# A change to a kernel

A Trainium2 kernel in Tile for eight cores. Each change is traced through the code before it is run; then its result is given, and at the end why.

## The inputs

From the reference program:

~~~python
kernel_name = 'mk_xattn_ffn_d1_seqx_r4_236a9b'
~~~

The reference program's inputs, by name, type and shape, before any split over the cores:

~~~text
x: bfloat16 [2, 1024, 256]
ctx_1024: bfloat16 [2, 154, 256]
L0_xattn_Wq: bfloat16 [256, 256]
L0_xattn_Wkv: bfloat16 [256, 512]
L0_xattn_Wout: bfloat16 [256, 256]
L0_xattn_bout: bfloat16 [256]
L0_ffn_Wg: bfloat16 [256, 8]
L0_ffn_W1: bfloat16 [8, 256, 512]
L0_ffn_W2: bfloat16 [8, 512, 256]
~~~

## The kernel

This version passes the check below.

~~~python
import numpy as np
import concourse.bass as bass
from concourse import mybir
from concourse.replica_groups import PhysicalAddress, get_dma_mask_from_physical, logical_to_physical_core_id
BF = mybir.dt.bfloat16
F32 = mybir.dt.float32
F16 = mybir.dt.float16
ALU = mybir.AluOpType
ACTF = mybir.ActivationFunctionType
AX = mybir.AxisListType
RG = [list(range(8))]
def input_shard_spec():
    return {
        "ctx_1024": ("core_a", None, None),
        "L0_xattn_Wq": (None, ("core_b", "hbm")),
    }
def _consts():
    p = np.arange(128)
    f = np.zeros((128, 260), np.float32)
    f[:, 0:128] = np.eye(128)
    for r in range(4):
        f[:, 128 + 32 * r:160 + 32 * r] = np.arange(32) / 32.0 - (0, 1, 33, 1057)[r]
    f[p, 256 + p // 32] = 1.0
    b = np.zeros((128, 565), np.float32)
    tri = BIG * (p[:, None] <= p[None, :])
    b[:, 0:128] = np.eye(128)
    b[:, 128:256] = tri
    b[:, 256:282] = BIG
    b[:, 282:308] = tri[:, 0:26]
    b[:, 308:436] = 1.0
    b[:, 436:564] = -1e30 * (p[:, None] < p[None, :])
    b[16::32, 564] = KROW
    return f, b
NC, NX = 154, 1024
HQ = 512
BIG = 1e38
KROW = 64.0
SAFE = 64.0
OCT = 22
def kernel(tc, ins, outs):
    nc = tc.nc
    import ml_dtypes
    cf, cb = _consts()
    x, ctx = ins["x"], ins["ctx_1024"]
    Wq, Wkv, Wout, bout = ins["L0_xattn_Wq"], ins["L0_xattn_Wkv"], ins["L0_xattn_Wout"], ins["L0_xattn_bout"]
    Wg, W1, W2 = ins["L0_ffn_Wg"], ins["L0_ffn_W1"], ins["L0_ffn_W2"]
    out = outs[0]
    cf_d = nc.inline_tensor(cf, name="cf_d")
    cb_d = nc.inline_tensor(cb.astype(ml_dtypes.bfloat16), name="cb_d")
    ci_d = nc.inline_tensor(np.eye(128).astype(np.float16), name="ci_d")
    PE, ACT, DVE = mybir.EngineType.PE, mybir.EngineType.Activation, mybir.EngineType.DVE
    with tc.sbuf_pool(name="w", bufs=1) as wp, tc.sbuf_pool(name="wk", bufs=2) as wk, \
            tc.psum_pool(name="ps", bufs=1) as pp:
        pid_s = nc.sync.partition_id()
        nc.scalar.preload_act_table_set("natural_log_exp_and_others")
        cbt = wp.tile([128, 565], BF, name="cbt")
        identh = wp.tile([128, 128], F16, name="identh")
        cx = wp.tile([77, 2, 256], BF, name="cx")
        wq0 = wp.tile([128, 2, 64], BF, name="wq0")
        wkv0 = wp.tile([128, 2, 2, 64], BF, name="wkv0")
        xb = wp.tile([128, 8, 256], BF, name="xb")
        nc.scalar.dma_start(out=cx[:], in_=ctx[0].rearrange("(j p) d -> p j d", p=77))
        nc.scalar.dma_start(out=cbt[:], in_=cb_d[:, :])
        nc.scalar.dma_start(out=identh[:], in_=ci_d[:, :])
        nc.scalar.dma_start(out=wq0[:], in_=Wq.rearrange("(c p) n -> p c n", p=128))
        won = wp.tile([128, 2, 256], BF, name="won")
        nc.scalar.dma_start(out=won[:], in_=Wout.rearrange("(c p) n -> p c n", p=128))
        wgb = wp.tile([128, 2, 8], BF, name="wgb")
        nc.scalar.dma_start(out=wgb[:], in_=Wg.rearrange("(c p) n -> p c n", p=128))
        goff = (pid_s % 4) * 64
        for t0, t1 in ((0, 2), (2, 4), (4, 8)):
            nc.sync.dma_start(
                out=xb[:, t0:t1, :],
                in_=x[bass.ds(pid_s // 4, 1), 128 * t0:128 * t1, :].rearrange("o (t p) d -> p (o t) d", p=128))
            if t1 == 4:
                for s_ in range(2):
                    nc.sync.dma_start(out=wkv0[:, :, s_, :],
                                      in_=Wkv[:, bass.ds(goff + 256 * s_, 64)].rearrange("(c p) n -> p c n", p=128))
        ident = cbt[:, 0:128]
        tri = cbt[:, 128:256]
        ones32 = cbt[:, 308:340]
        mask2 = cbt[:, 128:308]
        woT = wp.tile([128, 2, 4, 4, 32], BF, name="woT")
        krow = wp.tile([128, 1], F32, name="krow")
        nc.gpsimd.tensor_copy(krow[:], cbt[:, 564:565])
        wqp = wp.tile([128, 2, 4, 32], F16, name="wqp")
        wkp = wp.tile([128, 2, 4, 32], F16, name="wkp")
        wv = wp.tile([128, 2, 64], F16, name="wv")
        va = wp.tile([128, 10, 4, 32], F16, name="va")
        qz = wp.tile([128, 4, NX], F16, name="qz")
        nc.gpsimd.memset(wqp[:].rearrange("p c h d -> p (c h d)").bitcast(F32), 0.0)
        nc.gpsimd.memset(wkp[:].rearrange("p c h d -> p (c h d)").bitcast(F32), 0.0)
        nc.gpsimd.memset(qz[:].rearrange("p h n -> p (h n)").bitcast(F32)[:, 0:1024], 0.0)
        nc.gpsimd.tensor_copy(wqp[:, :, :, 0:16], wq0[:].rearrange("p c (h d) -> p c h d", h=4))
        nc.gpsimd.tensor_copy(wkp[:, :, :, 0:16], wkv0[:, :, 0, :].rearrange("p c (h d) -> p c h d", h=4))
        nc.gpsimd.tensor_copy(wv[:], wkv0[:, :, 1, :])
        nc.gpsimd.memset(woT[:].rearrange("p c g h d -> p (c g h d)").bitcast(F32), 0.0)
        nc.gpsimd.memset(va[:].rearrange("p c h d -> p (c h d)").bitcast(F32), 0.0)
        nc.gpsimd.memset(qz[:].rearrange("p h n -> p (h n)").bitcast(F32)[:, 1024:2048], 0.0)
        cft = wp.tile([128, 260], F32, name="cft")
        nc.sync.dma_start(out=cft[:], in_=cf_d[:, :])
        identf = cft[:, 0:128]
        wop0 = wp.tile([128, 4, 256], BF, name="wop0")
        wop = wp.tile([128, 4, 264], F16, name="wop")
        nc.gpsimd.memset(wop0[:].rearrange("p g n -> p (g n)").bitcast(F32), 0.0)
        wo_v = Wout.rearrange("(g h d) n -> h d g n", g=4, h=4)
        for h in range(4):
            nc.sync.dma_start(out=wop0[32 * h:32 * h + 16, :, :], in_=wo_v[h])
        bo = wp.tile([128, 256], BF, name="bo")
        nc.sync.dma_start(out=bo[:], in_=bout.rearrange("(o n) -> o n", o=1).broadcast_to([128, 256]))
        xr = wp.tile([128, 2, 256], BF, name="xr")
        for H in range(2):
            for b in range(2):
                nc.sync.dma_start(out=xr[64 * b:64 * b + 64, H, :],
                                  in_=x[b, bass.ds(pid_s * 64 + 512 * H, 64), :])
        w1t = wp.tile([128, 8, 2, 512], BF, name="w1t")
        w2t = wp.tile([128, 8, 4, 256], BF, name="w2t")
        for e in range(0, 8, 2):
            nc.sync.dma_start(out=w1t[:, e:e + 2], in_=W1[e:e + 2].rearrange("e (c p) n -> p e c n", p=128))
        for e in range(0, 8, 2):
            nc.sync.dma_start(out=w2t[:, e:e + 2], in_=W2[e:e + 2].rearrange("e (c p) n -> p e c n", p=128))
        catT = wp.tile([128, 2, NC + NX], F16, name="catT")
        kT = wp.tile([128, 1280], F16, name="kT")
        st = wp.tile([128, 8, 6], F32, name="st")
        mv = wp.tile([128, 8, 2], F32, name="mv")
        rs = wp.tile([128, 8], F32, name="rs")
        xn = wp.tile([128, 8, 256], F16, name="xn")
        epst = wp.tile([128, 1], F32, name="epst")
        xrb = wp.tile([128, 2, 256], F32, name="xrb")
        x1 = wp.tile([128, 2, 256], F32, name="x1")
        xtT = wp.tile([128, 2, 2, 128], BF, name="xtT")
        pr = wp.tile([128, 8, 2], F32, name="pr")
        pf = wp.tile([128, 8, 2], F32, name="pf")
        pwr = wp.tile([128, 8], F32, name="pwr")
        rvo = [wp.tile([128, 7, 256], BF, name=f"rvo{tt}") for tt in range(2)]
        for tt in range(2):
            nc.gpsimd.memset(rvo[tt][:].rearrange("p r d -> p (r d)").bitcast(F32), 0.0)
        nc.gpsimd.memset(pwr[:, 0:8], -0.5)
        ones16 = wp.tile([128, 128], F16, name="ones16")
        wgs = wp.tile([128, 2, 2, 8], F16, name="wgs")
        xrl = wp.tile([128, 2, 8], F32, name="xrl")
        nc.gpsimd.tensor_copy(wop[:, :, 0:256], wop0[:])
        nc.gpsimd.tensor_copy(ones16[:], cbt[:, 308:436])
        for H in range(2):
            nc.gpsimd.tensor_tensor(out=xrb[:, H, :], in0=xr[:, H, :], in1=bo[:], op=ALU.add)
        def coll(o, i, **kw):
            with tc.collective(replica_groups=RG, shared_outs=[o], sems=1) as cc:
                (r,) = cc.sems
                inc = cc.remote_dma_broadcast_einops(o, i, remote_sem=r, **kw)
                cc.wait_inc(r, inc, acquire=[o])
        def mtile(name, shape=(128, 512), dt=F32):
            return pp.tile(list(shape), dt, name=name, tag="m", bufs=2)
        def stats(t):
            nc.vector.bn_stats(out=st[:, t, :], in_=xb[:, t, :])
            nc.vector.bn_aggr(out=mv[:, t, :], in_=st[:, t, :])
        def rstd(sl):
            nc.scalar.activation(out=rs[:, sl], in_=mv[:, sl, 1], func=ACTF.Ln, bias=epst[:])
            nc.scalar.activation(out=rs[:, sl], in_=rs[:, sl], func=ACTF.Exp, scale=-0.5)
        def norm(t):
            nc.vector.tensor_scalar(out=xn[:, t, :], in0=xb[:, t, :], scalar1=mv[:, t, 0:1], scalar2=rs[:, t:t + 1],
                                    op0=ALU.subtract, op1=ALU.mult)
        def trans(t, copy):
            pt = mtile("ptx", (128, 2, 2, 128), F16)
            for u in range(2):
                for kc in range(2):
                    nc.tensor.transpose(out=pt[:, kc, u, :], in_=xn[:, t + u, 128 * kc:128 * kc + 128], identity=identh[:])
            copy(out=catT[:, :, NC + 128 * t:NC + 128 * t + 256].rearrange("p c (u k) -> p c u k", u=2), in_=pt[:])
        def proj(w, c0, n, name):
            ps = mtile(name)
            for kc in range(2):
                nc.tensor.matmul(ps[:, 0:n], lhsT=w[:, kc].rearrange("p h d -> p (h d)"),
                                 rhs=catT[:, kc, c0:c0 + n], start=kc == 0, stop=kc == 1)
            return ps
        def vproj(c0, c1):
            ps = mtile("vps")
            for c in range(c0, c1):
                n = min(128, NC + NX - 128 * c)
                for kc in range(2):
                    nc.tensor.matmul(ps[0:n, 64 * (c - c0):64 * (c - c0) + 64], lhsT=catT[:, kc, 128 * c:128 * c + n],
                                     rhs=wv[:, kc, :], start=kc == 0, stop=kc == 1)
            n = min(128, NC + NX - 128 * (c1 - 1))
            nc.vector.tensor_copy(va[0:n, c0:c1, :, 0:16],
                                  ps[0:n, 0:64 * (c1 - c0)].rearrange("p (t h d) -> p t h d", t=c1 - c0, h=4))
        def vcopy(out, in_):
            nc.vector.tensor_copy(out, in_)
        groups = []
        ORDER = [[0, 3, 1, 4, 2], [0, 1, 6, 2, 7, 3, 8, 5, 4]]
        FULL = [[0, 1], [0, 1, 2]]
        for H in range(2):
            q0 = HQ * H
            last = 4 * H + 4
            for ci, c in enumerate(ORDER[H]):
                off = max(0, 128 * (c - 1) - 26 - q0)
                for hp in range(2):
                    groups.append(dict(H=H, c=c, off=off, hp=hp, extra=c == last, n=HQ - off, stop=ci == len(ORDER[H]) - 1))
        Sps, Pt, acc = {}, {}, {}
        def emit_S(k, s=None):
            g = groups[k]
            if s is None:
                s = pp.tile([128, 2, 512], F32, name="s", tag="s", bufs=2)
            Sps[k] = s
            q0 = HQ * g["H"]
            full = g["c"] in FULL[g["H"]]
            parts = [(g["c"], 0, g["n"])]
            if g["extra"]:
                parts.append((g["c"] + 1, 154, 26))
            for c, p0, n in parts:
                for i in range(2):
                    h = g["hp"] + 2 * i
                    r = slice(0, 128) if full else slice(64 * i, 64 * i + 64)
                    nc.tensor.matmul(s[:, i, p0:p0 + n], lhsT=kT[r, 128 * c:128 * c + 128],
                                     rhs=qz[r, h, q0 + HQ - n:q0 + HQ], start=True, stop=True,
                                     tile_position=None if full else (64 * i, 0))
        def emit_exp(k):
            g = groups[k]
            if g["hp"] == 0 and k not in Pt:
                Pt[k] = wk.tile([128, 4, 512], BF, name="P", tag="P", bufs=5)
            P = Pt[k - g["hp"]]
            n = 180 if g["extra"] else g["n"]
            nc.scalar.activation(out=P[:, g["hp"]:4:2, 0:n], in_=Sps[k][:, :, 0:n], func=ACTF.Exp)
            if g["hp"] == 1:
                d = 128 * (g["c"] - 1) - 26 - HQ * g["H"]
                if g["extra"]:
                    nc.vector.tensor_tensor(out=P[:, :, 0:180], in0=P[:, :, 0:180],
                                            in1=mask2.unsqueeze(1).broadcast_to([128, 4, 180]), op=ALU.min)
                elif d >= 0:
                    nc.vector.tensor_tensor(out=P[:, :, 0:128], in0=P[:, :, 0:128],
                                            in1=tri.unsqueeze(1).broadcast_to([128, 4, 128]), op=ALU.min)
                elif d == -26:
                    nc.vector.tensor_tensor(out=P[:, :, 0:102], in0=P[:, :, 0:102],
                                            in1=tri[:, 26:128].unsqueeze(1).broadcast_to([128, 4, 102]), op=ALU.min)
        pvs, sms = {}, {}
        def emit_pv(k):
            g = groups[k]
            H, c, off = g["H"], g["c"], g["off"]
            P = Pt[k - 1]
            if c == 0 and H not in pvs:
                pvs[H] = pp.tile([128, 512], F32, name="pv", tag="pv", bufs=1)
                sms[H] = pp.tile([128, 512], F32, name="sm", tag="sm", bufs=1)
            parts = [(c, off, 0, HQ - off)]
            if g["extra"]:
                parts.append((c + 1, HQ - 26, 154, 26))
            for cc_, o, p0, n in parts:
                for h in range(4):
                    nc.tensor.matmul(pvs[H][32 * h:32 * h + 32, o:o + n], lhsT=va[:, cc_, h, :],
                                     rhs=P[:, h, p0:p0 + n], start=c == 0, stop=g["stop"], tile_position=(0, 32 * h))
        def emit_sum(k):
            g = groups[k]
            H, c, off = g["H"], g["c"], g["off"]
            P = Pt[k - 1]
            parts = [(off, 0, HQ - off)]
            if g["extra"]:
                parts.append((HQ - 26, 154, 26))
            for o, p0, n in parts:
                for h in range(4):
                    nc.tensor.matmul(sms[H][32 * h:32 * h + 32, o:o + n], lhsT=ones32, rhs=P[:, h, p0:p0 + n],
                                     start=c == 0, stop=g["stop"], tile_position=(0, 32 * h))
        oTs, recs, rvs = {}, {}, {}
        def norm_out(H, cuts):
            oTs[H] = oT = wk.tile([128, 512], F16, name="oT", tag="oT", bufs=2)
            rec = wk.tile([128, 512], F32, name="rec", tag="rec", bufs=2)
            for a, b in cuts:
                nc.scalar.activation(out=rec[:, a:b], in_=sms[H][:, a:b], func=ACTF.Ln)
            for a, b in cuts:
                nc.scalar.activation(out=rec[:, a:b], in_=rec[:, a:b], func=ACTF.Exp, scale=-1.0)
            for a, b in cuts:
                nc.vector.tensor_tensor(out=oT[:, a:b], in0=pvs[H][:, a:b], in1=rec[:, a:b], op=ALU.mult)
        def exchange(H):
            rv = wp.tile([128, 8, 64], F16, name=f"rv{H}")
            rvs[H] = rv
            coll(rv[:], oTs[H][:].rearrange("p (s f) -> p s f", s=8), rearrange="R p S f -> S p R f")
        D = {}
        def router_weights1():
            cs = mtile("cs")
            for kc in range(2):
                nc.tensor.matmul(cs[:, 0:8], lhsT=onesb, rhs=wgb[:, kc, :], start=kc == 0, stop=kc == 1)
            wgc = wp.tile([128, 2, 8], F32, name="wgc")
            for kc in range(2):
                nc.vector.scalar_tensor_tensor(out=wgc[:, kc, :], in0=cs[:, 0:8], scalar=-1.0 / 256, in1=wgb[:, kc, :],
                                               op0=ALU.mult, op1=ALU.add)
            nc.vector.tensor_copy(wgs[:, :, 0, :], wgc[:])
            nc.vector.tensor_tensor(out=wgs[:, :, 1, :], in0=wgc[:], in1=wgs[:, :, 0, :], op=ALU.subtract)
            tp = mtile("wot", (128, 2, 256), BF)
            for kc in range(2):
                for c in range(2):
                    nc.tensor.transpose(out=tp[:, kc, 128 * c:128 * c + 128], in_=won[:, c, 128 * kc:128 * kc + 128], identity=ident)
            nc.vector.tensor_copy(woT[:, :, :, :, 0:16], tp[:].rearrange("p c (g h d) -> p c g h d", g=4, h=4))
        def router_weights2():
            ww = mtile("ww")
            for g in range(4):
                for kc in range(2):
                    nc.tensor.matmul(ww[:, 16 * g:16 * g + 16], lhsT=woT[:, kc, g].rearrange("p h d -> p (h d)"),
                                     rhs=wgs[:, kc].rearrange("p s e -> p (s e)"), start=kc == 0, stop=kc == 1)
            wws = wp.tile([128, 4, 2, 8], F32, name="wws")
            nc.vector.tensor_copy(wws[:], ww[:, 0:64].rearrange("p (g s e) -> p g s e", g=4, s=2))
            nc.vector.tensor_tensor(out=wop[:, :, 256:264], in0=wws[:, :, 0, :], in1=wws[:, :, 1, :], op=ALU.add)
        def router_residual1():
            xrT = wp.tile([128, 3, 2, 128], BF, name="xrT")
            tp = mtile("xrt", (128, 3, 2, 128), BF)
            for j, src in enumerate((xr[:, 0, :], xr[:, 1, :], bo[:])):
                for kc in range(2):
                    nc.tensor.transpose(out=tp[:, j, kc, :], in_=src[:, 128 * kc:128 * kc + 128], identity=ident)
            nc.vector.tensor_copy(xrT[:], tp[:])
            D["xrT"] = xrT
        def router_residual2():
            xrT = D["xrT"]
            lp = mtile("xrl")
            for H in range(2):
                for i, j in enumerate((H, 2)):
                    for kc in range(2):
                        nc.tensor.matmul(lp[:, 16 * H:16 * H + 16], lhsT=xrT[:, j, kc, :], rhs=wgs[:, kc].rearrange("p s e -> p (s e)"),
                                         start=i + kc == 0, stop=i + kc == 2)
            xl = wp.tile([128, 2, 2, 8], F32, name="xl")
            nc.vector.tensor_copy(xl[:], lp[:, 0:32].rearrange("p (h s e) -> p h s e", h=2, s=2))
            nc.vector.tensor_tensor(out=xrl[:], in0=xl[:, :, 0, :], in1=xl[:, :, 1, :], op=ALU.add)
        def post1(H):
            y = mtile("y")
            for g in range(4):
                for b in range(2):
                    nc.tensor.matmul(y[64 * b:64 * b + 64, 0:264], lhsT=rvs[H][:, 4 * b + g, :], rhs=wop[:, g, :],
                                     start=g == 0, stop=g == 3, tile_position=(0, 64 * b))
            nc.vector.tensor_tensor(out=x1[:, H, :], in0=y[:, 0:256], in1=xrb[:, H, :], op=ALU.add)
            st2 = wk.tile([128, 6], F32, name="st2", tag="st2")
            mv2 = wk.tile([128, 2], F32, name="mv2", tag="mv2")
            ve = wk.tile([128, 1], F32, name="ve", tag="ve")
            nc.vector.bn_stats(out=st2[:], in_=x1[:, H, :])
            nc.vector.bn_aggr(out=mv2[:], in_=st2[:])
            nc.vector.tensor_scalar(out=ve[:], in0=mv2[:, 1:2], scalar1=1e-5, scalar2=None, op0=ALU.add)
            rs2 = wk.tile([128, 1], F32, name="rs2", tag="rs2")
            nc.gpsimd.tensor_tensor(out=rs2[:], in0=ve[:], in1=pwr[:, 0:1], op=ALU.pow)
            lg = wk.tile([128, 8], F32, name="lg", tag="lg")
            nc.vector.tensor_tensor(out=lg[:], in0=y[:, 256:264], in1=xrl[:, H, :], op=ALU.add)
            mx = wk.tile([128, 1], F32, name="mx", tag="mx")
            nc.vector.tensor_reduce(out=mx[:], in_=lg[:], op=ALU.max, axis=AX.X)
            nc.vector.tensor_scalar(out=lg[:], in0=lg[:], scalar1=mx[:], scalar2=0.5, op0=ALU.subtract, op1=ALU.mult)
            D["mv2", H], D["lg", H], D["rs2", H] = mv2, lg, rs2
        def post2(H):
            lg, rs2 = D["lg", H], D["rs2", H]
            ex = wk.tile([128, 8], F32, name="ex", tag="ex")
            se = wk.tile([128, 1], F32, name="se", tag="se")
            D["ex", H], D["se", H] = ex, se
            if H == 0:
                nc.scalar.activation(out=lg[:], in_=lg[:], func=ACTF.Exp, scale=rs2[:])
                nc.vector.scalar_tensor_tensor(out=ex[:], in0=lg[:], scalar=1.0, in1=lg[:], op0=ALU.mult, op1=ALU.mult, accum_out=se[:])
                return
            th = wk.tile([128, 8], F32, name="th", tag="th")
            nc.scalar.activation(out=th[:], in_=lg[:], func=ACTF.Tanh, scale=rs2[:])
            dn = wk.tile([128, 8], F32, name="dn", tag="dn")
            nc.vector.tensor_scalar(out=dn[:], in0=th[:], scalar1=-1.0, scalar2=1.0, op0=ALU.mult, op1=ALU.add)
            nc.vector.tensor_scalar(out=th[:], in0=th[:], scalar1=1.0, scalar2=0.0, op0=ALU.add, op1=ALU.max)
            nc.vector.reciprocal(out=dn[:], in_=dn[:])
            nc.vector.scalar_tensor_tensor(out=ex[:], in0=th[:], scalar=1.0, in1=dn[:], op0=ALU.mult, op1=ALU.mult, accum_out=se[:])
        def post3(H):
            ex, se = D["ex", H], D["se", H]
            nc.vector.reciprocal(out=se[:], in_=se[:])
            nc.vector.tensor_scalar(out=pr[:, :, H], in0=ex[:], scalar1=se[:], scalar2=2.0**-OCT, op0=ALU.mult, op1=ALU.max)
            nc.vector.tensor_scalar(out=pf[:, :, H], in0=pr[:, :, H].bitcast(mybir.dt.int32), scalar1=2.0**-23 / (OCT + 1),
                                    scalar2=-(127.0 - OCT) / (OCT + 1), op0=ALU.mult, op1=ALU.add)
        def post3b(H):
            xt = wk.tile([128, 256], BF, name="xt", tag="xt")
            nc.vector.tensor_scalar(out=xt[:], in0=x1[:, H, :], scalar1=D["mv2", H][:, 0:1], scalar2=D["rs2", H][:],
                                    op0=ALU.subtract, op1=ALU.mult)
            D["xt", H] = xt
        def post4(H):
            tps = mtile("tps", (128, 2, 128), BF)
            for kc in range(2):
                nc.tensor.transpose(out=tps[:, kc, :], in_=D["xt", H][:, 128 * kc:128 * kc + 128], identity=ident)
            nc.vector.tensor_copy(xtT[:, :, H, :], tps[:])
        wnat = wp.tile([128, 8, 4, 32], F16, name="wnat")
        nc.gpsimd.memset(wnat[:].rearrange("p t h d -> p (t h d)").bitcast(F32), 0.0)
        am = wp.tile([128, 3], F32, name="am")
        am4 = wp.tile([128, 4], F32, name="am4")
        nmax = wp.tile([128, 8, 4], F32, name="nmax")
        s4 = wp.tile([128, 4], F32, name="s4")
        safe = wp.tile([128, 1], mybir.dt.int32, name="safe")
        def absmax(o, i):
            nc.vector.tensor_reduce(out=o, in_=i, op=ALU.max, axis=AX.X, apply_absolute_value=True)
        def bound1():
            absmax(am4[:, 0:1], qs[:, 0:HQ])
            absmax(am4[:, 2:3], kT[:, 0:NC + HQ])
        def bound1b():
            absmax(am4[:, 3:4], kT[:, NC + HQ:NC + NX])
            absmax(am4[:, 1:2], qs[:, HQ:NX])
            nc.vector.tensor_tensor(out=am[:, 0:2], in0=am4[:, 0:3:2], in1=am4[:, 1:4:2], op=ALU.max)
            nc.vector.tensor_tensor(out=am[:, 2:3], in0=am[:, 0:1], in1=am[:, 1:2], op=ALU.mult)
        def bound2():
            bp = mtile("bp")
            nc.tensor.matmul(bp[0:1, 0:4], lhsT=am[:, 2:3], rhs=cft[:, 256:260], start=True, stop=True)
            nc.vector.tensor_scalar(out=s4[0:1, :], in0=bp[0:1, 0:4], scalar1=SAFE, scalar2=None, op0=ALU.is_le)
            nc.vector.tensor_reduce(out=safe[0:1, :], in_=s4[0:1, :], op=ALU.min, axis=AX.X)
        def guard():
            ok = nc.values_load(safe[0:1, 0:1], engines=[PE, ACT, DVE],
                                skip_runtime_bounds_check_because="the value is only compared with 0")
            with tc.If(ok == 0):
                sa, sb = Sps[12], Sps[11]
                saf, sbf = sa[:].rearrange("p a n -> p (a n)"), sb[:].rearrange("p a n -> p (a n)")
                for t in range(8):
                    for h in range(4):
                        w = 128 * t + 282
                        for c0 in range(0, w, 512):
                            c1 = min(c0 + 512, w)
                            o = saf[:, c0:c1] if c0 < 1024 else sbf[:, 0:c1 - c0]
                            d0, d1 = max(c0, w - 128), c1
                            nc.tensor.matmul(o, lhsT=qz[:, h, 128 * t:128 * t + 128], rhs=kT[:, c0:c1], start=True, stop=d0 >= d1)
                            if d0 < d1:
                                nc.tensor.matmul(o[:, d0 - c0:d1 - c0], lhsT=ident, rhs=cbt[:, 436 + d0 - w + 128:436 + d1 - w + 128],
                                                 start=False, stop=True)
                        nc.vector.tensor_reduce(out=nmax[:, t, h:h + 1], in_=saf[:, 0:min(w, 1024)], op=ALU.max, axis=AX.X)
                        if w > 1024:
                            nc.vector.tensor_reduce(out=am[:, 0:1], in_=sbf[:, 0:w - 1024], op=ALU.max, axis=AX.X)
                            nc.vector.tensor_tensor(out=nmax[:, t, h:h + 1], in0=nmax[:, t, h:h + 1], in1=am[:, 0:1], op=ALU.max)
                nc.vector.tensor_scalar(out=wnat[:, :, :, 16], in0=nmax[:], scalar1=-1.0 / KROW, scalar2=None, op0=ALU.mult)
                for t in range(8):
                    nc.tensor.matmul(saf[:, 128 * t:128 * t + 128], lhsT=wnat[:, t].rearrange("p h d -> p (h d)"), rhs=identh[:],
                                     start=True, stop=True)
                for H in range(2):
                    nc.vector.tensor_tensor(out=qs[:, HQ * H:HQ * H + HQ], in0=qs[:, HQ * H:HQ * H + HQ],
                                            in1=sa[:, H, :], op=ALU.add)
                    q_spread(H)
                for k in range(12):
                    if k < 10:
                        Pt[k] = Pt[8]
                    emit_S(k, (sa, sb)[k % 2])
                    emit_exp(k)
                    if k < 10 and k % 2:
                        emit_pv(k)
                        emit_sum(k)
                emit_S(12, sa)
        onesb = cbt[:, 308:436]
        qs = wp.tile([128, NX], F16, name="qs")
        def q_spread(H):
            for h in range(4):
                r = slice(32 * h, 32 * h + 32)
                nc.vector.tensor_copy(qz[r, h, HQ * H:HQ * H + HQ], qs[r, HQ * H:HQ * H + HQ])
        Y = wp.tile([128, 8, 2, 256], BF, name="Y")
        units = [(ep, H) for H in range(2) for ep in range(4)]
        F, ys = {}, {}
        def ffn1(ui, js=(0, 1)):
            ep, H = units[ui]
            for j in js:
                if j == 0:
                    F[ui] = pp.tile([128, 2, 4, 128], F32, name="hps", tag="s", bufs=2)
                ffn1_mm(F[ui][:, j], ui, j)
        def ffn1_mm(o, ui, j):
            ep, H = units[ui]
            for fc in range(4):
                for kc in range(2):
                    nc.tensor.matmul(o[:, fc, :], lhsT=w1t[:, 2 * ep + j, kc, 128 * fc:128 * fc + 128],
                                     rhs=xtT[:, kc, H, :], start=kc == 0, stop=kc == 1)
        def ffn1_early(ui, j):
            if j == 0:
                F[ui] = wk.tile([128, 2, 4, 128], F16, name="pre", tag="pre", bufs=2)
            o = mtile("hs", (128, 4, 128))
            ffn1_mm(o, ui, j)
            nc.vector.tensor_copy(F[ui][:, j], o[:])
        def ffn_gelu(ui):
            hT = wk.tile([128, 2, 4, 128], BF, name="hT", tag="hT", bufs=8)
            nc.scalar.activation(out=hT[:], in_=F[ui][:], func=ACTF.Gelu)
            F[ui] = hT
        def ffn2(ui, js=(0, 1)):
            ep, H = units[ui]
            for j in js:
                if j == 0:
                    ys[ui] = pp.tile([128, 2, 256], F32, name="yps", tag="pv" if ui == 2 else "m", bufs=1 if ui == 2 else 2)
                for fc in range(4):
                    nc.tensor.matmul(ys[ui][:, j, :], lhsT=F[ui][:, j, fc, :], rhs=w2t[:, 2 * ep + j, fc, :],
                                     start=fc == 0, stop=fc == 3)
        def ffn_keep(ui):
            ep, H = units[ui]
            nc.scalar.copy(out=Y[:, 2 * ep:2 * ep + 2, H, :], in_=ys[ui][:])
        man = tc.manual_schedule(engines={ACT, PE})
        man.__enter__()
        if True:
            nc.vector.memset(epst[:], 1e-5)
            nc.vector.memset(kT[:, NC + NX:1280], 0.0)
            cps = mtile("cps", (128, 2, 2, 128), BF)
            for j in range(2):
                for kc in range(2):
                    nc.tensor.transpose(out=cps[:, kc, j, 0:77], in_=cx[:, j, 128 * kc:128 * kc + 128], identity=ident[0:77, 0:77])
            nc.scalar.copy(out=catT[:, :, 0:NC].rearrange("p c (j k) -> p c j k", j=2), in_=cps[:, :, :, 0:77])
            stats(0)
            stats(1)
            rstd(slice(0, 2))
            stats(2)
            stats(3)
            rstd(slice(2, 4))
            ps = proj(wkp, 0, NC, "kps")
            nc.scalar.activation(out=kT[:, 0:NC], in_=ps[:, 0:NC], func=ACTF.Identity, bias=krow[:])
            norm(0)
            norm(1)
            trans(0, nc.scalar.copy)
            norm(2)
            norm(3)
            trans(2, nc.scalar.copy)
            for t in range(4, 8):
                stats(t)
            rstd(slice(4, 8))
            ps = mtile("qps")
            for j in range(2):
                for kc in range(2):
                    nc.tensor.matmul(ps[:, 256 * j:256 * j + 256], lhsT=wqp[:, kc].rearrange("p h d -> p (h d)"),
                                     rhs=catT[:, kc, NC + 256 * j:NC + 256 * j + 256], start=kc == 0, stop=kc == 1)
            nc.scalar.mul(out=qs[:, 0:HQ], in_=ps[:], mul=0.25)
            ps = proj(wkp, NC, HQ, "kps")
            nc.scalar.activation(out=kT[:, NC:NC + HQ], in_=ps[:], func=ACTF.Identity, bias=krow[:])
            norm(4)
            norm(5)
            q_spread(0)
            emit_S(0)
            emit_S(1)
            vproj(0, 5)
            norm(6)
            norm(7)
            def q_late():
                ps = proj(wqp, NC + HQ, HQ, "qps")
                nc.vector.tensor_scalar(out=qs[:, HQ:2 * HQ], in0=ps[:], scalar1=0.25, scalar2=None, op0=ALU.mult)
                q_spread(1)
            def k_late():
                ps = proj(wkp, NC + HQ, HQ, "kps")
                nc.vector.tensor_scalar(out=kT[:, NC + HQ:NC + 2 * HQ], in0=ps[:], scalar1=krow[:], scalar2=None, op0=ALU.add)
            hooks = {
                0: [lambda: trans(4, vcopy)],
                1: [lambda: trans(6, vcopy)],
                2: [k_late, bound1],
                3: [lambda: vproj(5, 9), lambda: vproj(9, 10)],
                5: [q_late, bound1b],
                11: [lambda: norm_out(0, [(0, 512)]), lambda: exchange(0), router_weights1, router_residual1],
                13: [router_weights2, router_residual2],
                16: [lambda: post1(0)],
                20: [lambda: post2(0), lambda: post3b(0), lambda: post3(0)],
                21: [lambda: post4(0)],
                22: [lambda: ffn1_early(0, 0)],
                23: [lambda: ffn1_early(0, 1)],
                24: [lambda: ffn1_early(1, 0)],
            }
            NG = len(groups)
            pend, pends = [], []
            for k in range(NG):
                emit_exp(k)
                if k == 10:
                    bound2()
                if k == 11:
                    guard()
                if k + 2 < NG:
                    emit_S(k + 2)
                lag = 3 if 10 <= k < 14 else 1
                new = pend and groups[pend[0]]["H"] < groups[k]["H"]
                if pends and pends[0] not in pend and (pends[0] <= k - lag - 1 or new):
                    emit_sum(pends.pop(0))
                while pend and (pend[0] <= k - lag or new):
                    emit_pv(pend.pop(0))
                    if new:
                        while pends:
                            emit_sum(pends.pop(0))
                        new = False
                if groups[k]["hp"] == 1:
                    pend.append(k)
                    pends.append(k)
                for f in hooks.get(k, []):
                    f()
            while pends:
                emit_sum(pends.pop(0))
            while pend:
                emit_pv(pend.pop(0))
            norm_out(1, [(0, 256), (256, 512)])
        exchange(1)
        ffn1(2)
        ffn1_early(1, 1)
        ffn1(3)
        ffn_gelu(0)
        ffn_gelu(1)
        post1(1)
        ffn2(0)
        ffn_gelu(2)
        ffn_keep(0)
        post2(1)
        post3(1)
        post3b(1)
        ffn2(1)
        ffn_gelu(3)
        ffn_keep(1)
        ffn2(2, (0,))
        post4(1)
        ffn2(2, (1,))
        ffn_keep(2)
        rp = wp.tile([128, 8, 2], F32, name="rp")
        coll(rp[:], pf[:], rearrange="R p S f -> S p R f")
        ffn1(4)
        ffn_gelu(4)
        NR = 4
        cn = wp.tile([128, NR], F32, name="cn")
        val = rp[:].rearrange("p r f -> p (r f)")
        A, B = (0,), (1,)
        steps = [[(ffn2, 3, A), (ffn2, 3, B)],
                 [(ffn1, 5, A), (ffn1, 5, B), (ffn1, 6, A)],
                 [(ffn1, 6, B), (ffn2, 4, A), (ffn2, 4, B)],
                 [(ffn1, 7, A), (ffn1, 7, B), (ffn2, 5, A)]]
        acts = [[(ffn_keep, 3)], [(ffn_gelu, 5)], [(ffn_gelu, 6), (ffn_keep, 4)], [(ffn_gelu, 7)]]
        part = None
        for r in range(NR):
            for f, u, js in steps[r]:
                f(u, js)
            thr = cft[:, 128 + 32 * r:160 + 32 * r]
            cmp_ = wk.tile([128, 32, 16], F16, name="cmp", tag="cmp")
            tot = pp.tile([128, 512], F32, name="tot", tag="sm", bufs=1)
            v = val.unsqueeze(1).broadcast_to([128, 32, 16])
            t_ = thr.unsqueeze(2).broadcast_to([128, 32, 16])
            if r == 0:
                nc.vector.tensor_tensor(out=cmp_[:], in0=v, in1=t_, op=ALU.is_ge)
            else:
                nc.vector.scalar_tensor_tensor(out=cmp_[:], in0=v, scalar=cn[:, r - 1:r], in1=t_, op0=ALU.subtract, op1=ALU.is_ge)
            c8 = wk.tile([128, 32, 8], F16, name="c8", tag="c8")
            nc.vector.tensor_tensor(out=c8[:], in0=cmp_[:, :, 0:8], in1=cmp_[:, :, 8:16], op=ALU.add)
            for j in range(8):
                nc.tensor.matmul(tot[:, 0:32], lhsT=ones16[:], rhs=c8[:, :, j], start=j == 0, stop=j == 7)
            for f, u in acts[r]:
                f(u)
            if r < NR - 1:
                nv = wk.tile([128, 16], F32, name="nv", tag="nv")
                if r == 0:
                    nc.vector.tensor_scalar(out=nv[:], in0=val, scalar1=32.0, scalar2=None, op0=ALU.mult)
                else:
                    nc.vector.tensor_scalar(out=nv[:], in0=val, scalar1=cn[:, r - 1:r], scalar2=32.0, op0=ALU.subtract, op1=ALU.mult)
                val = nv[:]
            ind = wk.tile([128, 32], F32, name="ind", tag="ind")
            nc.vector.tensor_scalar(out=ind[:], in0=tot[:, 0:32], scalar1=256.0, scalar2=None, op0=ALU.is_ge, op1=ALU.add,
                                    accum_out=cn[:, r:r + 1])
            w_ = 32.0 ** -(r + 1)
            lo = wk.tile([128, 1], F32, name="lo", tag="lo")
            if r == 0:
                nc.vector.tensor_scalar(out=lo[:], in0=cn[:, 0:1], scalar1=w_, scalar2=-sum(32.0 ** -(q + 1) for q in range(NR)),
                                        op0=ALU.mult, op1=ALU.add)
            else:
                nc.vector.scalar_tensor_tensor(out=lo[:], in0=cn[:, r:r + 1], scalar=w_, in1=part, op0=ALU.mult, op1=ALU.add)
            part = lo[:]
        tha = wp.tile([128, 8], F32, name="tha")
        coll(tha[:].rearrange("p (r f) -> p r f", f=1), part, repeat="R p f -> S p R f")
        ffn2(5, B)
        ffn_keep(5)
        ffn2(6)
        ffn_keep(6)
        ffn2(7)
        ffn_keep(7)
        sel = wp.tile([128, 8, 2], F32, name="sel")
        nc.vector.tensor_tensor(out=sel[:], in0=pf[:], in1=tha[:].unsqueeze(2).broadcast_to([128, 8, 2]), op=ALU.is_ge)
        key = wp.tile([128, 8, 2], F32, name="key")
        nc.vector.scalar_tensor_tensor(out=key[:], in0=sel[:], scalar=2.0**-40, in1=pr[:], op0=ALU.max, op1=ALU.mult)
        km = wp.tile([128, 2], F32, name="km")
        nc.vector.tensor_reduce(out=km[:], in_=key[:].rearrange("p e t -> p t e"), op=ALU.max, axis=AX.X)
        gt = wp.tile([128, 2, 8, 2], BF, name="gt")
        dgs = wp.tile([128, 2, 8, 128], BF, name="dgs")
        occ = tc.collective(replica_groups=RG, shared_outs=[rvo[0][:], rvo[1][:]], sems=2)
        oc = occ.__enter__()
        oc.wait_entry_barrier(synchronizes=[rvo[0][:], rvo[1][:]])
        for tt in range(2):
            nc.vector.scalar_tensor_tensor(out=gt[:, tt], in0=key[:, :, tt].unsqueeze(2).broadcast_to([128, 8, 2]),
                                           scalar=km[:, tt:tt + 1], in1=pr[:, :, tt].unsqueeze(2).broadcast_to([128, 8, 2]),
                                           op0=ALU.is_equal, op1=ALU.mult)
            of = wp.tile([128, 256], BF, name=f"of{tt}")
            acc_ = pp.tile([128, 512], F32, name="acc_", tag=("pv", "sm")[tt], bufs=1)
            for e0, e1 in ((0, 4), (4, 8)):
                nc.vector.tensor_tensor(out=dgs[:, tt, e0:e1].rearrange("p e (i j) -> p e i j", j=2),
                                        in0=ident.rearrange("p (i j) -> p i j", j=2).unsqueeze(1).broadcast_to([128, e1 - e0, 64, 2]),
                                        in1=gt[:, tt, e0:e1].unsqueeze(2).broadcast_to([128, e1 - e0, 64, 2]), op=ALU.mult)
            for e in range(8):
                nc.tensor.matmul(acc_[:, 0:256], lhsT=dgs[:, tt, e, :], rhs=Y[:, e, tt, :], start=e == 0, stop=e == 7)
            nc.vector.tensor_tensor(out=of[:], in0=acc_[:, 0:256], in1=x1[:, tt, :], op=ALU.add)
            for arm in tc.SwitchCoreId([mybir.EngineType.Pool], n=128):
                rank = arm.logical % 8
                phys = [logical_to_physical_core_id(arm.logical - rank + r, arm.node_id_4) for r in range(8)]
                if rank:
                    to = PhysicalAddress.from_phys(phys[0], node_id=arm.node_id_4)
                    oc.remote_dma(rvo[tt][:, rank - 1, :], of[:], remote_sem=oc.sems[tt], pid=to.pnc, routing_id=to.rid,
                                  dma_engine_mask=get_dma_mask_from_physical(phys[rank], phys[0]))
                else:
                    oc.wait_inc(oc.sems[tt], sum(get_dma_mask_from_physical(p, phys[0]).bit_count() for p in phys[1:]),
                                acquire=[rvo[tt][:]])
            for b in range(2):
                nc.scalar.dma_start(out=out[b, 512 * tt:512 * tt + 64, :], in_=of[64 * b:64 * b + 64, :])
            for b in range(2):
                nc.sync.dma_start(out=out[b, 512 * tt + 64:512 * tt + 512, :].rearrange("(r i) d -> i r d", r=7),
                                  in_=rvo[tt][64 * b:64 * b + 64, :, :])
        occ.__exit__(None, None, None)
        man.__exit__(None, None, None)
~~~

## The check

Each version is built for the chip and then run in the instruction-level simulator with its race detector on. The run must end, and the outputs must be finite and agree with the reference within bounds. A version can fail by a data race, a semaphore race, a deadlock, NaN or inf, wrong values, a read of memory that it has not written, or a refusal by the build. The simulator fills memory that was never written with NaN and refuses most reads of bytes that still belong to an earlier tile. Tile gives a tile its slot at its first write; tiles of one tag take their slots in the order in which the code first writes them, while other ready work may be reordered; a deadlock over slots is found when the kernel is built. The race detector takes semaphore waits and drains, with what follows from them, as order. Queue order serves between TensorE's matmuls and transposes, except in the row-tile case below; on another engine it does not order a compute instruction's write after an earlier compute instruction's read, whatever the distance. It also counts as data races, when nothing orders them, two engines on one PSUM bank and 32-partition quadrant, reads included; two matmuls from different row tiles of one tiling mode into one bank and quadrant; and two Pool instructions in which different Q7 cores both read or both write the same 16 partitions, the cores being counted from each operand's start partition. A wait on an engine's compute instruction covers its earlier compute instructions. Most reads of SBUF or PSUM bytes last written under another tensor's name are refused, padding included.

## Change 1, to the kernel above

~~~diff
--- before.py
+++ after.py
@@ -132,9 +132,11 @@
         pr = wp.tile([128, 8, 2], F32, name="pr")
         pf = wp.tile([128, 8, 2], F32, name="pf")
         pwr = wp.tile([128, 8], F32, name="pwr")
-        rvo = [wp.tile([128, 7, 256], BF, name=f"rvo{tt}") for tt in range(2)]
+        rvo = {}
         for tt in range(2):
-            nc.gpsimd.memset(rvo[tt][:].rearrange("p r d -> p (r d)").bitcast(F32), 0.0)
+            for b in range(2):
+                rvo[tt, b] = t_ = wp.tile([128, 7, 256], BF, name=f"rvo{tt}{b}")
+                nc.gpsimd.memset(t_[:].rearrange("p r d -> p (r d)").bitcast(F32), 0.0)
         nc.gpsimd.memset(pwr[:, 0:8], -0.5)
         ones16 = wp.tile([128, 128], F16, name="ones16")
         wgs = wp.tile([128, 2, 2, 8], F16, name="wgs")
@@ -649,9 +651,10 @@
         nc.vector.tensor_reduce(out=km[:], in_=key[:].rearrange("p e t -> p t e"), op=ALU.max, axis=AX.X)
         gt = wp.tile([128, 2, 8, 2], BF, name="gt")
         dgs = wp.tile([128, 2, 8, 128], BF, name="dgs")
-        occ = tc.collective(replica_groups=RG, shared_outs=[rvo[0][:], rvo[1][:]], sems=2)
+        parts = [rvo[tt, b][64 * b:64 * b + 64] for tt in range(2) for b in range(2)]
+        occ = tc.collective(replica_groups=RG, shared_outs=parts, sems=4)
         oc = occ.__enter__()
-        oc.wait_entry_barrier(synchronizes=[rvo[0][:], rvo[1][:]])
+        oc.wait_entry_barrier(synchronizes=parts)
         for tt in range(2):
             nc.vector.scalar_tensor_tensor(out=gt[:, tt], in0=key[:, :, tt].unsqueeze(2).broadcast_to([128, 8, 2]),
                                            scalar=km[:, tt:tt + 1], in1=pr[:, :, tt].unsqueeze(2).broadcast_to([128, 8, 2]),
@@ -668,17 +671,18 @@
             for arm in tc.SwitchCoreId([mybir.EngineType.Pool], n=128):
                 rank = arm.logical % 8
                 phys = [logical_to_physical_core_id(arm.logical - rank + r, arm.node_id_4) for r in range(8)]
-                if rank:
-                    to = PhysicalAddress.from_phys(phys[0], node_id=arm.node_id_4)
-                    oc.remote_dma(rvo[tt][:, rank - 1, :], of[:], remote_sem=oc.sems[tt], pid=to.pnc, routing_id=to.rid,
-                                  dma_engine_mask=get_dma_mask_from_physical(phys[rank], phys[0]))
-                else:
-                    oc.wait_inc(oc.sems[tt], sum(get_dma_mask_from_physical(p, phys[0]).bit_count() for p in phys[1:]),
-                                acquire=[rvo[tt][:]])
-            for b in range(2):
-                nc.scalar.dma_start(out=out[b, 512 * tt:512 * tt + 64, :], in_=of[64 * b:64 * b + 64, :])
+                for b in range(2):
+                    i, o = 2 * tt + b, rvo[tt, b][64 * b:64 * b + 64]
+                    if rank:
+                        to = PhysicalAddress.from_phys(phys[0], node_id=arm.node_id_4)
+                        oc.remote_dma(o[:, rank - 1, :], of[64 * b:64 * b + 64], remote_sem=oc.sems[i], pid=to.pnc, routing_id=to.rid,
+                                      dma_engine_mask=get_dma_mask_from_physical(phys[rank], phys[0]))
+                    else:
+                        oc.wait_inc(oc.sems[i], sum(get_dma_mask_from_physical(p, phys[0]).bit_count() for p in phys[1:]),
+                                    acquire=[o])
+            nc.scalar.dma_start(out=out[:, 512 * tt:512 * tt + 64, :], in_=of[:].rearrange("(b i) d -> b i d", b=2))
             for b in range(2):
                 nc.sync.dma_start(out=out[b, 512 * tt + 64:512 * tt + 512, :].rearrange("(r i) d -> i r d", r=7),
-                                  in_=rvo[tt][64 * b:64 * b + 64, :, :])
+                                  in_=rvo[tt, b][64 * b:64 * b + 64, :, :])
         occ.__exit__(None, None, None)
         man.__exit__(None, None, None)
~~~

### Trace

1. The diff in order.
 - Hunk 1: `rvo` becomes a dict of four tiles `rvo{tt}{b}`, each [128, 7, 256] BF, each zeroed by Pool.
 - Hunk 2: `parts` holds four half-tile views, rows 64b to 64b+64. The collective takes `shared_outs=parts`, `sems=4`, and the entry barrier names `parts`.
 - Hunk 3a: each arm loops over b, with semaphore `i = 2 * tt + b`. A sender issues two 64-partition remote DMAs and rank 0 makes two waits.
 - Hunk 3b: the two `nc.scalar.dma_start` stores of `of` become one, with source `of[:].rearrange("(b i) d -> b i d", b=2)`.
 - Hunk 3c: the sync stores read `rvo[tt, b]` on the same rows as before.

2. Space. One tile is 7·256·2 = 3584 bytes per partition, so two more add 7168 bytes. The large entries are w1t 16384, w2t 16384, P 20480, hT 16384, qz 8192, Y 8192 and rvo 14336, and the rest is tens of KiB of smaller tiles. The whole is about 165 to 170 KB against about 208 KiB usable. This is not near the limit.

3. Names. `t_` in hunk 1 is rebound later in the radix loop by `t_ = thr.unsqueeze(2)...`. The dict keeps its own reference, so nothing is lost. `parts` at kernel level does not touch the local `parts` in `emit_S`, `emit_pv` and `emit_sum`, because each assigns its own before use. No closure depends on the outer `i`, `o` or `b`.

4. First writes of the four receive buffers. `nc.gpsimd.memset(t_[:]...bitcast(F32), 0.0)` covers 128 partitions × 896 fp32 words, which is all 3584 bytes. Each memset starts at partition 0, so Q7 core k always serves 16k to 16k+15, and no two cores write the same partitions. A rank other than 0 later stores zeros from its buffers, all written under the same name. The bytes are covered.

5. Does a remote write race with the memset? `oc.wait_entry_barrier(synchronizes=parts)` names rows 0–63 of `rvo[tt,0]` and rows 64–127 of `rvo[tt,1]`. These are exactly the rows that the remote DMAs write, and each overlaps its full-tile memset. The other half of each tile is never written remotely and never read. The collective takes the same rows as `shared_outs=parts`, and together with the barrier line that closes the question.

6. Remote DMAs by hand.
 - tt=0, b=0, rank 1: `o = rvo[0,0][0:64]`, destination `o[:, 0, :]` = [64, 256], source `of[0:64]` = [64, 256], semaphore 0.
 - tt=0, b=1, rank 4: destination rows 64–127, slot 3, source `of[64:128]`, semaphore 1.
 - tt=1, b=1, rank 7: slot 6 of 7, semaphore 3.

 Shapes agree and slot indices stay in 0..6. Both sides have the partition as dim 0 with a step of one row.

7. Semaphore counts. The mask passed by the sender is `get_dma_mask_from_physical(phys[rank], phys[0])`, and rank 0 waits for the sum of the bit counts over `phys[1:]`. Each of the four semaphores receives exactly one DMA from each of seven senders, so each has its own sum. No two DMAs of different b share a semaphore, so one half's completions cannot fill the other half's count. How the remote call counts its increments lies outside the printed lines, but only the partition count per transfer changed, from 128 to 64, and the mask is passed to each DMA whole.

8. Can the two waits in one arm block each other? Rank 0 waits on semaphore 0 and then on 1. The senders issue both DMAs without waiting for rank 0 in between. Pool on rank 0 holds no work that the senders need for tt=0. For tt=1 the sender's `of` depends on its own matmuls. There is no cycle.

9. Sync stores. With tt=0, b=1, the source is `rvo[0,1][64:128, :, :]`, shape [64, 7, 256], and the destination is `out[1, 64:512, :]` viewed as i r d, also [64, 7, 256]. `acquire=[o]` names exactly those rows. The Scalar store writes rows 0–63 of the same batch and the sync store rows 64–511, so the two are disjoint in DRAM.

10. The merged Scalar store. The destination is `out[:, 512*tt:512*tt+64, :]`, shape [2, 64, 256], so the shapes agree. The source starts from an SBUF tile [128, 256] BF with a row of 256 elements. The view `(b i) d -> b i d` gives [step, count] pairs [64·256, 2], [256, 64], [1, 256]. Dim 0 is b, a step of 64 partitions; dim 1 is i, a step of one whole partition. Is that legal for a DMA on the SBUF side? The Trainium skill's page "DMA: Bandwidth & Descriptors" says of an SBUF-side pattern whose non-leading dim steps whole partitions that the DGE takes the partition from dim 0 alone and applies later steps inside that partition's row. The kernel builds, but the addresses are wrong.

11. Following that with numbers: for b=0, i=0 the 512 bytes of `of` in partition 0 are read, which is right. For i=1 the offset is 256 elements, so the read goes to bytes 512–1023 after the start of `of` in partition 0, not to partition 1. For i=63 it ends 64·512 = 32768 bytes after that start. For b=1 the same run starts in partition 64. The tile's row is only 512 bytes, so 63 of 64 reads in each half lie past the tile, over bytes of whatever tile is allocated next or that nobody wrote. The exemption on that page is for a destination walked through a shape register; this is a plain source.

12. Could the two outer dims fold into one partition step? On the source, 64·256 is exactly 64 times 256, so [256, 128] would describe it. On the destination, batch 1 is not 64 rows after batch 0, so that side needs its batch dim. No printed line shows the builder folding the source or cutting the DMA in two. Everywhere else the code keeps the partition as dim 0 on the SBUF side and loops over b, as in `xr[64 * b:64 * b + 64, H, :]` and the sync stores.

13. Weighing. The buffer split, barrier, semaphores and sync stores hold. The fault is the merged Scalar store, reached on every schedule and every core after the first `of` is made. Under the DGE rule it reads bytes past `of` that belong to other tiles or were never written, which the simulator should refuse before any comparison. A refusal at build is the second possibility. A pass requires the access pattern to be read flat across partitions, so the forecast keeps a sizeable chance for it. The expected first failure is a read outside the tile.

Verdict before the run: it reads memory that it has not written, or goes out of bounds (chance of passing: 40 in 100).

### Result

The version read memory that it had not written, or went out of bounds.

~~~text
concourse.bass_interp.WorkerFailure: Worker process crashed during simulation: 1 (exit code 1), 2 (exit code 1), 3 (exit code 1), 4 (exit code 1), 5 (exit code 1), 6 (exit code 1), 7 (exit code 1), 8 (exit code 1)
Worker 1 raised ValueError: of0_1366: access pattern [[16384, 2], [1, 16384]] at element offset 0, with 2-byte elements, spans bytes [0, 32768) of each partition, counted from the tensor's first byte there, but the tensor's bytes there are [0, 512). On trn2 a run past the end does not wrap into the next partition: it lands on whatever is allocated after the tensor in the same one. Keep the access inside the tensor, or allocate one tensor that covers the whole range
(The other workers' errors are in this exception's `raised`, and on stderr.)
~~~

## Trying a fix

Steps 10 and 11 found this. The message's [[16384, 2], [1, 16384]] on `of0_1366` is the merged Scalar store's source: 16384 two-byte elements make the 32768 bytes of step 11, against a 512-byte row. A repair is one store per b; no other printed view repeats the slip.

~~~diff
--- before.py
+++ after.py
@@ -681,5 +681,6 @@
                         oc.wait_inc(oc.sems[i], sum(get_dma_mask_from_physical(p, phys[0]).bit_count() for p in phys[1:]),
                                     acquire=[o])
-            nc.scalar.dma_start(out=out[:, 512 * tt:512 * tt + 64, :], in_=of[:].rearrange("(b i) d -> b i d", b=2))
+            for b in range(2):
+                nc.scalar.dma_start(out=out[b, 512 * tt:512 * tt + 64, :], in_=of[64 * b:64 * b + 64, :])
             for b in range(2):
                 nc.sync.dma_start(out=out[b, 512 * tt + 64:512 * tt + 512, :].rearrange("(r i) d -> i r d", r=7),
~~~

Each source is now [64, 256] with the partition in dim 0, so no read leaves the 512-byte row, and the two destinations are disjoint. The split buffers, four semaphores and the barrier stay. The crash may have hidden a fault there: the count of a 64-partition remote DMA against the mask sum, or the half-tile views in the barrier. Both look consistent in the code, so a pass is likely. Chance of passing: 88 in 100.

The patched version passed the check.

The run confirms that one store per b closes the out-of-bounds read and that no other fault lay behind it under this check; the patched version was not run on a chip. The patch cures the fault and adds no wait. It gives up the merging of the two Scalar stores, a part of the change, and keeps the four buffers and semaphores. No other printed place needs mending.

## Why change 1 failed

The rule that decides the case is in the Trainium skill's page "DMA: Bandwidth & Descriptors": on the SBUF side the partition comes from dim 0 alone, and later steps run on along the same partition. Before the change, `of[64 * b:64 * b + 64, :]` in a loop over b kept dim 0 as the partition.

A chip would be harmed too: that page measured on trn2 that such a DMA builds, runs and reads whatever is allocated after the tensor. Rows 1 to 63 of each half would be wrong (not run).

The trace in hindsight. The forecast was right; step 10 decided it and step 11 followed it.

Step 8 is false in "Rank 0 waits on semaphore 0 and then on 1": `oc.wait_inc` without `block_collective=True` only declares the counts, so Pool waits on neither there, and later accesses of the `acquire=[o]` rows are held. Its conclusion of no cycle stands.

Step 12 left open how the builder folds the source. The message settles that: i and d were joined, not b and i. Step 7 rested on the unprinted counting of `oc.remote_dma`; the failing run does not settle that, but the patched version passed with those counts unchanged.

To carry over. When separate DMAs over partition slices are merged through a `rearrange` that splits the partition axis of an SBUF tile, write out the [step, count] pairs: a non-leading dim that steps a whole row runs past the tile inside one partition.
